# A change to a kernel

A Trainium2 kernel in raw Bass. Each change is traced through the code before it is run; then its result is given, and at the end why.

## The inputs

The reference program's inputs, by name, type and shape:

~~~text
L0_attn_x: float32 [8, 1024, 256]
L0_attn_Wg: float32 [384, 256]
L0_attn_Wi: float32 [384, 256]
L0_attn_conv_w: float32 [384, 1, 4]
L0_attn_conv_b: float32 [384]
L0_attn_lru_Wi: float32 [384, 384]
L0_attn_lru_bi: float32 [384]
L0_attn_lru_Wg: float32 [384, 384]
L0_attn_lru_bg: float32 [384]
L0_attn_lam: float32 [384]
L0_attn_Wo: float32 [256, 384]
L0_ffn_W_r: float32 [256, 256]
L0_ffn_W_k: float32 [256, 256]
L0_ffn_W_v: float32 [256, 256]
L0_ffn_mu_r: float32 [256]
L0_ffn_mu_k: float32 [256]
~~~

## The kernel

This version passes the check below. Parts that the changes do not touch are left out, as marked.

~~~python
from contextlib import ExitStack
import concourse.bass as bass
from concourse import mybir
ALU = mybir.AluOpType
ACT = mybir.ActivationFunctionType
F32 = mybir.dt.float32
F32R = mybir.dt.float32r
P = 128
T = 512
TT = T // P
TAPS = 4
HALO = TAPS - 1
EPS = 1e-5
PARTS = 2
PT = T // PARTS
WARM_UP = 22
BIAS_STEPS = 3
SETUP_STEPS = 21
def param_columns(D, H):
    kd, kh = D // P, H // P
    at, out = 0, {}
    for name, n in (("conv_w", kh * TAPS), ("conv_b", kh), ("bi", kh), ("bg", kh), ("lam", kh),
# ... lines 23 to 34 left out
def hawk_rwkv_block(nc: bass.Bass, x: bass.AP, weights: bass.AP, params: bass.AP, out: bass.AP, D, H):
    NTOK = x.shape[0]
    GROUPS = NTOK // T
    SEQS = GROUPS // 2
    KD, KH = D // P, H // P
    PCOL, _ = param_columns(D, H)
    WCOL, WTOTAL = weight_columns(D, H)
    assert T == 512 and KD == 2 and KH == 3 and GROUPS % 2 == 0 and WTOTAL == 4 * KH * T
    x_groups = x.rearrange("(g j p) d -> g p j d", p=P, j=TT)
    out_groups = out.rearrange("(g j p) d -> g p j d", p=P, j=TT)
    with ExitStack() as ctx:
        def sb(name, shape, dt=F32):
            return ctx.enter_context(nc.sbuf_tensor(name, shape, dt))
        def sem(name):
            return ctx.enter_context(nc.semaphore(name))
        def sems(name, n):
            return [sem(f"{name}{k}") for k in range(n)]
        psA = ctx.enter_context(nc.psum_tensor("psA", [P, KH, T], F32))
        psB = ctx.enter_context(nc.psum_tensor("psB", [P, KH, T], F32))
        psC = ctx.enter_context(nc.psum_tensor("psC", [P, KD, T], F32))
        psV = psA[:, 0:KD, :].rearrange("p a (b d) -> p (a b) d", d=D)
        psCt = psC[:, :, :].rearrange("p a (b d) -> p (a b) d", d=D)
        w_hi = sb("w_hi", [P, WTOTAL], F32R)
        w_lo = sb("w_lo", [P, WTOTAL], F32R)
        par = sb("par", [P, params.shape[1]])
# ... lines 60 to 62 left out
        half_c = sb("half_c", [P, KH])
        full_c = sb("full_c", [P, KH])
        sp = sb("sp", [P, 8, KH])
        beta_bias = sb("beta_bias", [P, 1])
        minus_half = sb("minus_half", [P, TT])
        x_in = [sb(f"x_in{k}", [P, TT, D]) for k in range(2)]
# ... lines 69 to 73 left out
        tanh_r = sb("tanh_r", [P, TT, D])
        acc = [sb(f"acc{k}", [P, TT, D]) for k in range(2)]
# ... lines 76 to 85 left out
        ksq_hi = sb("ksq_hi", [P, KD, T], F32R)
        ksq_lo = sb("ksq_lo", [P, KD, T], F32R)
# ... lines 88 to 91 left out
        hb = [sb(f"hb{k}", [P, KH, T]) for k in range(2)]
        a2 = sb("a2", [P, KH, T])
        alpha = sb("alpha", [P, KH, T])
        z = [sb(f"z{k}", [P, KH, T]) for k in range(2)]
        z_hi = sb("z_hi", [P, KH, T], F32R)
        z_lo = sb("z_lo", [P, KH, T], F32R)
        h_last = sb("h_last", [P, KH])
        stage = [z[0], z[1], hb[0], hb[1]]
        SLAB = KH * T
        W_V_COLUMNS = (WCOL["W_v"][0], WCOL["W_v"][0] + WCOL["W_v"][1] * WCOL["W_v"][2])
        def scaled_parts(lo, hi):
            a, b = W_V_COLUMNS
            return [(lo, a, 1.0), (a, b, 0.5), (b, hi, 1.0)] if lo < a < b < hi else [(lo, hi, 1.0)]
        def pcol(name, k=0, n=1):
            at = PCOL[name][0]
            return par[:, at + k:at + k + n]
        def weight(tile, name, k, a, b):
            at, _, n = WCOL[name]
            return tile[:, at + k * n + a:at + k * n + b]
        w_loaded = sems("w_loaded", 4)
        p_loaded = sem("p_loaded")
        w_hi_ready = sem("w_hi_ready")
        w_lo_ready = sems("w_lo_ready", 4)
        w_v_lo_ready = sem("w_v_lo_ready")
        setup_dve = sem("setup_dve")
        setup_act = sem("setup_act")
        setup_pool = sem("setup_pool")
        x_first = sems("x_first", TT)
        x_loaded = sems("x_loaded", 2)
        out_stored = sems("out_stored", 2)
        stats_ready = sem("stats_ready")
# ... lines 123 to 156 left out
        rg_taken = sems("rg_taken", KH)
        alpha_ready = sem("alpha_ready")
# ... lines 159 to 163 left out
        z_ready = sem("z_ready")
        z_hi_ready = sem("z_hi_ready")
        z_lo_ready = sem("z_lo_ready")
        v_ready = sem("v_ready")
        v_taken = sem("v_taken")
        resid_added = sem("resid_added")
        o_ready = sem("o_ready")
        out_ready = sem("out_ready")
        end_beta = sem("end_beta")
        end_xb = sem("end_xb")
        end_h = sem("end_h")
        end_z = sem("end_z")
        end_z_hi = sem("end_z_hi")
        end_z_lo = sem("end_z_lo")
        end_o = sem("end_o")
        end_out = sem("end_out")
        end_stored = sem("end_stored")
        def for_all_groups(eng, step):
            step(0, 0, 0, 0, False)
            step(1, 0, 1, 1, False)
            with eng.Fori(1, SEQS - 1) as seq:
                step(seq * 2, seq, 0, 2, False)
                step(seq * 2 + 1, seq, 1, 2, False)
            step(GROUPS - 2, SEQS - 1, 0, 2, False)
            step(GROUPS - 1, SEQS - 1, 1, 2, True)
        block = ctx.enter_context(nc.Block())
        @block.sync
        def _(sp_eng):
            def load_x(g, odd):
                sp_eng.dma_start(x_in[odd][:, :, :],
                                 x_groups[bass.ds(g, 1)].rearrange("g p j d -> (g p) j d")
                                 ).then_inc(x_loaded[odd], 16)
            def store(g, odd):
                sp_eng.wait_ge(out_ready, g + 1)
                sp_eng.dma_start(out_groups[bass.ds(g, 1)].rearrange("g p j d -> (g p) j d"),
                                 acc[odd][:, :, :]).then_inc(out_stored[odd], 16)
            for j in range(TT):
                sp_eng.dma_start(x_in[0][:, j, :], x[j * P:(j + 1) * P, :]).then_inc(x_first[j], 16)
            for k in range(4):
                sp_eng.dma_start(stage[k][:, :, :].rearrange("p a b -> p (a b)"),
                                 weights[:, k * SLAB:(k + 1) * SLAB]).then_inc(w_loaded[k], 16)
            load_x(1, 1)
            def step(g, seq, odd, ago, last):
                if not (isinstance(g, int) and g + 2 >= GROUPS):
                    sp_eng.wait_ge(resid_added, g + 1)
                    load_x(g + 2, odd)
                if ago:
                    store(g - 1, 1 - odd)
            for_all_groups(sp_eng, step)
            for n in range(PARTS):
                sp_eng.wait_ge(end_out, n + 1)
                tiles = slice(n * TT // PARTS, (n + 1) * TT // PARTS)
                sp_eng.dma_start(out_groups[GROUPS - 1][:, tiles, :], acc[1][:, tiles, :]).then_inc(end_stored, 16)
            sp_eng.wait_ge(out_stored[0], 16 * SEQS)
            sp_eng.wait_ge(out_stored[1], 16 * (SEQS - 1))
            sp_eng.wait_ge(end_stored, 16 * PARTS)
        @block.tensor
        def _(pe):
            def product(dst, name, m, rhs_hi, rhs_lo, lo_sem, count):
                _, K, _ = WCOL[name]
# ... lines 224 to 227 left out
                if lo_sem is not None:
                    pe.wait_ge(lo_sem, count)
                for k in range(K):
                    mm = nc.tensor.matmul(dst, weight(w_hi, name, k, a, b), rhs_lo[:, k, :],
                                          start=False, stop=(k == K - 1))
                return mm
            def product_by_token(dst, name, lhs_hi, lhs_lo, tiles=range(TT)):
                _, K, n = WCOL[name]
                for j in tiles:
                    t = slice(j * P, (j + 1) * P)
                    for k in range(K):
                        nc.tensor.matmul(dst[:, j, :], lhs_hi[:, k, t], weight(w_hi, name, k, 0, n),
                                         start=(k == 0), stop=False)
                        nc.tensor.matmul(dst[:, j, :], lhs_hi[:, k, t], weight(w_lo, name, k, 0, n),
                                         start=False, stop=False)
                    for k in range(K):
                        mm = nc.tensor.matmul(dst[:, j, :], lhs_lo[:, k, t], weight(w_hi, name, k, 0, n),
                                              start=False, stop=(k == K - 1))
                return mm
            def transpose_input(g, first):
                if not first:
                    pe.wait_ge(xn_ready, g)
                    pe.wait_ge(r_taken, g)
                for j in range(TT):
                    if first:
                        pe.wait_ge(xn_first[j], 1)
                    for k in range(KD):
                        mm = nc.tensor.transpose(psC[:, k, j * P:(j + 1) * P], xn[:, j, k * P:(k + 1) * P],
                                                 ident[:, :])
                mm.then_inc(xt_ready, 1)
            def project(g):
                pe.wait_ge(z_hi_ready, g + 1)
                pe.wait_ge(z_lo_ready, g + 1)
                product_by_token(psCt, "Wo", z_hi, z_lo).then_inc(o_ready, 1)
# ... lines 262 to 264 left out
            transpose_input(0, True)
            def step(g, seq, odd, ago, last):
                if not ago:
                    pe.wait_ge(w_lo_ready[0], 1)
                pe.wait_ge(xt_hi_ready, g + 1)
                if ago:
                    pe.wait_ge(v_taken, g)
                    pe.wait_ge(ig_taken[KH - 1], g)
                for c in range(KH):
                    product(psA[:, c, :], "Wi", c, xt_hi, xt_lo, xt_lo_ready if c == 0 else None, g + 1
                            ).then_inc(u_ready[c], 1)
                pe.wait_ge(xk_hi_ready, g + 1)
                if ago >= 2:
                    pe.wait_ge(out_ready, g - 1)
                for c in range(KD):
                    mm = product(psC[:, c, :], "W_k", c, xk_hi, xk_lo, xk_lo_ready if c == 0 else None, g + 1)
                mm.then_inc(k_ready, 1)
                if not ago:
                    pe.wait_ge(w_lo_ready[1], 1)
                if ago:
                    pe.wait_ge(rg_taken[KH - 1], g)
                for c in range(KH):
                    mm = product(psB[:, c, :], "Wg", c, xt_hi, xt_lo, None, 0)
                mm.then_inc(gate_ready, 1)
                pe.wait_ge(xr_hi_ready, g + 1)
                pe.wait_ge(xr_lo_ready, g + 1)
                pe.wait_ge(k_taken, g + 1)
                product_by_token(psCt, "W_r", xr_hi, xr_lo).then_inc(r_ready, 1)
                if not ago:
                    pe.wait_ge(w_lo_ready[2], 1)
                for c in range(KH):
                    pe.wait_ge(y_hi_ready[c], g + 1)
                    pe.wait_ge(u_taken[c], g + 1)
                for c in range(KH):
                    product(psA[:, c, :], "lru_Wi", c, y_hi, y_lo, y_lo_ready if c == 0 else None, g + 1
                            ).then_inc(ig_ready[c], 1)
                if not last:
                    transpose_input(g + 1, False)
                if not ago:
                    pe.wait_ge(w_lo_ready[3], 1)
                pe.wait_ge(gate_taken, g + 1)
                for c in range(KH):
                    product(psB[:, c, :], "lru_Wg", c, y_hi, y_lo, None, 0).then_inc(rg_ready[c], 1)
                if not ago:
                    pe.wait_ge(w_v_lo_ready, 1)
                pe.wait_ge(ksq_lo_ready, g + 1)
                pe.wait_ge(ig_taken[KD - 1], g + 1)
                product_by_token(psV, "W_v", ksq_hi, ksq_lo).then_inc(v_ready, 1)
                if ago:
                    if last:
                        pe.wait_ge(r_taken, g + 1)
                    else:
                        pe.wait_ge(xt_taken, g + 2)
                    project(g - 1)
            for_all_groups(pe, step)
            pe.wait_ge(out_ready, GROUPS - 1)
            for n in range(PARTS):
                pe.wait_ge(end_z_hi, n + 1)
                pe.wait_ge(end_z_lo, n + 1)
                product_by_token(psCt, "Wo", z_hi, z_lo, range(n * TT // PARTS, (n + 1) * TT // PARTS)
                                 ).then_inc(end_o, 1)
        @block.scalar
        def _(act):
            def round_weights(k):
                act.wait_ge(w_loaded[k], 16)
                lo, hi = k * SLAB, (k + 1) * SLAB
                raw = stage[k][:, :, :].rearrange("p a b -> p (a b)")
                for a, b, scale in scaled_parts(lo, hi):
                    last = nc.scalar.activation(w_hi[:, a:b], raw[:, a - lo:b - lo], ACT.Copy, scale=scale)
                last.then_inc(w_hi_ready, 1)
            act.dma_start(par[:, :], params).then_inc(p_loaded, 16)
            act.wait_ge(setup_dve, 1)
            nc.scalar.activation(sp[:, 1, :], sp[:, 0, :], ACT.Exp).then_inc(setup_act, 1)
            round_weights(0)
            def take_transposed(g, first):
# ... lines 340 to 357 left out
            def step(g, seq, odd, ago, last):
# ... lines 359 to 370 left out
                nc.scalar.activation(ksq[:, :, :], psC[:, :, :], ACT.Relu).then_inc(k_taken, 1)
                act.wait_ge(k_taken, g + 1)
                if ago:
                    act.wait_ge(v_ready, g)
                nc.scalar.activation(ksq_hi[:, :, :], ksq[:, :, :], ACT.Square)
                nc.scalar.activation(ksq[:, :, :], ksq[:, :, :], ACT.Square).then_inc(ksq_ready, 1)
                act.wait_ge(gate_ready, g + 1)
                if not ago:
                    act.wait_ge(w_lo_ready[0], 1)
                elif ago >= 2:
                    act.wait_ge(z_lo_ready, g - 1)
                else:
                    act.wait_ge(w_lo_ready[1], 1)
                nc.scalar.activation(z[odd][:, :, :], psB[:, :, :], ACT.Gelu).then_inc(gate_taken, 1)
                act.wait_ge(r_ready, g + 1)
                if ago:
                    act.wait_ge(v_taken, g)
                nc.scalar.activation(tanh_r[:, :, :], psCt, ACT.Tanh, scale=0.5).then_inc(r_taken, 1)
                if ago >= 2:
                    act.wait_ge(z_ready, g - 1)
                elif ago:
                    act.wait_ge(w_lo_ready[3], 1)
                    act.wait_ge(w_v_lo_ready, 1)
                else:
# ... lines 395 to 406 left out
                for c in range(KH):
                    act.wait_ge(rg_ready[c], g + 1)
                    nc.scalar.activation(a2[:, c, :], psB[:, c, :], ACT.Tanh, scale=0.5,
                                         bias=half_bg[:, c:c + 1]).then_inc(rg_taken[c], 1)
                    act.wait_ge(rg_taken[c], g + 1)
                    nc.scalar.activation(alpha[:, c, :], a2[:, c, :], ACT.Exp, scale=half_c[:, c:c + 1],
                                         bias=half_c[:, c:c + 1])
                    e = nc.scalar.activation(a2[:, c, :], a2[:, c, :], ACT.Exp, scale=full_c[:, c:c + 1],
                                             bias=full_c[:, c:c + 1])
                e.then_inc(alpha_ready, 1)
                if not last:
                    make_beta(g)
            act.wait_ge(setup_dve, BIAS_STEPS)
            act.wait_ge(setup_pool, 4)
            for_all_groups(act, step)
            act.wait_ge(alpha_ready, GROUPS)
            for n in range(PARTS):
                t = slice(n * PT, (n + 1) * PT)
                nc.scalar.activation(a2[:, :, t], a2[:, :, t], ACT.Sqrt, bias=beta_bias[:, 0:1],
                                     scale=-0.25 * (1 - 2.0 ** -24)).then_inc(end_beta, 1)
            act.wait_ge(o_ready, GROUPS - 1)
            for n in range(PARTS):
                t = slice(n * PT, (n + 1) * PT)
                act.wait_ge(end_z, n + 1)
                nc.scalar.activation(z_hi[:, :, t], z[1][:, :, t], ACT.Copy).then_inc(end_z_hi, 1)
        @block.vector
        def _(dve):
            done = [0]
            def after(ins):
                done[0] += 1
                ins.then_inc(setup_dve, 1)
                dve.wait_ge(setup_dve, done[0])
            V = nc.vector
            def stats_of(g, seq, odd, first=False):
                if not first:
                    dve.wait_ge(x_loaded[odd], (seq + odd) * 16)
                for j in range(TT):
                    if first:
                        dve.wait_ge(x_first[j], 16)
                    e = V.bn_stats(stats[:, j, :], x_in[odd][:, j, :])
                e.then_inc(stats_ready, 1)
            def aggregate(g):
                for j in range(TT):
                    e = V.bn_aggr(mean_var[:, j, :], stats[:, j, :])
                e.then_inc(mean_ready, 1)
                dve.wait_ge(mean_ready, g + 1)
                V.tensor_scalar(var_eps[:, :], mean_var[:, :, 1], EPS, None, ALU.add).then_inc(vareps_ready, 1)
# ... lines 454 to 471 left out
                    V.tensor_copy(u[:, :, 0:HALO], u[:, :, T:T + HALO]).then_inc(u_halo, 1)
                else:
                    V.memset(u[:, :, 0:HALO], 0.0).then_inc(u_halo, 1)
            def mix(g, odd, first):
                dve.wait_ge(xt_taken, g + 1)
                V.tensor_tensor(xt_lo[:, :, :], xt[:, :, 1:1 + T], xt_hi[:, :, :].bitcast(F32), ALU.subtract
                                ).then_inc(xt_lo_ready, 1)
                if not first:
                    dve.wait_ge(xr_lo_ready, g)
                V.tensor_tensor(xr[:, :, :], xt[:, :, 1:1 + T], xt[:, :, 0:T], ALU.subtract).then_inc(diff_ready, 1)
                dve.wait_ge(diff_ready, g + 1)
                if not first:
                    dve.wait_ge(xk_lo_ready, g)
                for k in range(KD):
                    V.scalar_tensor_tensor(out=xk[:, k, :], in0=xr[:, k, :], scalar=pcol("mu_k", k),
                                           in1=xt[:, k, 0:T], op0=ALU.mult, op1=ALU.add).then_inc(xk_ready[k], 1)
                for k in range(KD):
                    V.scalar_tensor_tensor(out=xr[:, k, :], in0=xr[:, k, :], scalar=pcol("mu_r", k),
                                           in1=xt[:, k, 0:T], op0=ALU.mult, op1=ALU.add).then_inc(xr_ready[k], 1)
                if not first:
                    dve.wait_ge(k_ready, g)
                    dve.wait_ge(r_ready, g)
                for k in range(KD):
                    dve.wait_ge(xk_ready[k], g + 1)
                V.tensor_copy(xk_hi[:, :, :], xk[:, :, :]).then_inc(xk_hi_ready, 1)
                if first:
                    dve.wait_ge(xk_hi_ready, 1)
                    V.tensor_tensor(xk_lo[:, :, :], xk[:, :, :], xk_hi[:, :, :].bitcast(F32), ALU.subtract
                                    ).then_inc(xk_lo_ready, 1)
                for k in range(KD):
                    dve.wait_ge(xr_ready[k], g + 1)
                V.tensor_copy(xr_hi[:, :, :], xr[:, :, :]).then_inc(xr_hi_ready, 1)
                set_xt_halo(1 - odd)
# ... lines 505 to 517 left out
            def recur(g, seq, odd):
# ... lines 519 to 529 left out
                V.tensor_tensor(z[odd][:, :, :], z[odd][:, :, :], hb[odd][:, :, :], ALU.mult).then_inc(z_ready, 1)
            def finish(g, odd):
                dve.wait_ge(o_ready, g + 1)
                dve.wait_ge(resid_added, g + 1)
                V.tensor_tensor(acc[odd][:, :, :], psCt, acc[odd][:, :, :], ALU.add).then_inc(out_ready, 1)
            def derive_decay():
                dve.wait_ge(setup_act, 1)
                after(V.tensor_scalar(sp[:, 2, :], sp[:, 1, :], 2.0, None, ALU.add))
                after(V.reciprocal(sp[:, 3, :], sp[:, 2, :]))
                after(V.tensor_tensor(sp[:, 4, :], sp[:, 1, :], sp[:, 3, :], ALU.mult))
                after(V.tensor_tensor(sp[:, 5, :], sp[:, 4, :], sp[:, 4, :], ALU.mult))
                TERMS = 9
                after(V.tensor_scalar(sp[:, 6, :], sp[:, 5, :], 1.0 / (2 * TERMS + 1), None, ALU.mult))
                for n in range(TERMS - 1, 0, -1):
                    after(V.scalar_tensor_tensor(out=sp[:, 6, :], in0=sp[:, 6, :], scalar=1.0 / (2 * n + 1),
                                                 in1=sp[:, 5, :], op0=ALU.add, op1=ALU.mult))
                after(V.scalar_tensor_tensor(out=sp[:, 7, :], in0=sp[:, 6, :], scalar=1.0, in1=sp[:, 4, :],
                                             op0=ALU.add, op1=ALU.mult))
                after(V.tensor_scalar(sp[:, 6, :], lam, 0.0, None, ALU.max))
                after(V.scalar_tensor_tensor(out=sp[:, 2, :], in0=sp[:, 7, :], scalar=2.0, in1=sp[:, 6, :],
                                             op0=ALU.mult, op1=ALU.add))
                after(V.tensor_scalar(half_c[:, :], sp[:, 2, :], -4.0, None, ALU.mult))
                after(V.tensor_scalar(full_c[:, :], sp[:, 2, :], -8.0, None, ALU.mult))
                assert done[0] == SETUP_STEPS
            def split_weights(k, a, b, scale, ready):
                dve.wait_ge(w_hi_ready, k + 1)
                raw = stage[k][:, :, :].rearrange("p a b -> p (a b)")
                V.scalar_tensor_tensor(out=w_lo[:, a:b], in0=raw[:, a - k * SLAB:b - k * SLAB], scalar=scale,
                                       in1=w_hi[:, a:b].bitcast(F32), op0=ALU.mult, op1=ALU.subtract
                                       ).then_inc(ready, 1)
            set_xt_halo(0)
            set_u_halo(0)
            dve.wait_ge(p_loaded, 16)
            lam = pcol("lam", 0, KH)
            after(V.scalar_tensor_tensor(out=sp[:, 0, :], in0=lam, scalar=-1.0, in1=lam, op0=ALU.mult, op1=ALU.min))
            after(V.tensor_scalar(half_bi[:, :], pcol("bi", 0, KH), 0.5, None, ALU.mult))
            after(V.tensor_scalar(half_bg[:, :], pcol("bg", 0, KH), 0.5, None, ALU.mult))
            assert done[0] == BIAS_STEPS
            stats_of(0, 0, 0, first=True)
            dve.wait_ge(stats_ready, 1)
            aggregate(0)
            normalise(0, 0, True)
            split_weights(0, 0, SLAB, 1.0, w_lo_ready[0])
            mix(0, 0, True)
            def step(g, seq, odd, ago, last):
                convolve_tap(g, 2)
                if ago and not last:
                    stats_of(g + 1, seq + odd, 1 - odd)
                convolve_tap(g, 1)
                convolve_tap(g, 0)
                if ago:
                    dve.wait_ge(rg_ready[KH - 1], g)
                for c in range(KH):
                    dve.wait_ge(conv_tap[0][c], g + 1)
                    V.tensor_copy(y_hi[:, c, :], y[:, c, :]).then_inc(y_hi_ready[c], 1)
                if ago and not last:
                    dve.wait_ge(stats_ready, g + 2)
                for c in range(KH):
                    dve.wait_ge(y_hi_ready[c], g + 1)
                    e = V.tensor_tensor(y_lo[:, c, :], y[:, c, :], y_hi[:, c, :].bitcast(F32), ALU.subtract)
                e.then_inc(y_lo_ready, 1)
                if not ago:
                    split_weights(3, *W_V_COLUMNS, 0.5, w_v_lo_ready)
                    stats_of(g + 1, seq + odd, 1 - odd)
                    dve.wait_ge(stats_ready, g + 2)
                if not last:
                    set_u_halo(1 - odd)
                    aggregate(g + 1)
                if ago:
                    gate_input(g - 1, 1 - odd)
                if not last:
                    normalise(g + 1, 1 - odd, False)
                if ago:
                    recur(g - 1, seq + (odd - 1), 1 - odd)
                else:
                    derive_decay()
                dve.wait_ge(ig_taken[KH - 1], g + 1)
                V.scalar_tensor_tensor(out=hb[odd][:, :, :], in0=hb[odd][:, :, :], scalar=1.0, in1=y[:, :, :],
                                       op0=ALU.add, op1=ALU.mult).then_inc(iy_ready, 1)
                if not last:
                    mix(g + 1, 1 - odd, False)
                dve.wait_ge(v_ready, g + 1)
                dve.wait_ge(r_taken, g + 1)
                if ago >= 2:
                    dve.wait_ge(out_stored[odd], seq * 16)
                V.scalar_tensor_tensor(out=acc[odd][:, :, :], in0=tanh_r[:, :, :], scalar=1.0, in1=psV,
                                       op0=ALU.add, op1=ALU.mult).then_inc(v_taken, 1)
                if ago and not last:
                    finish(g - 1, 1 - odd)
            for_all_groups(dve, step)
            dve.wait_ge(h_last_ready, SEQS)
            dve.wait_ge(iy_ready, GROUPS)
            dve.wait_ge(gate_taken, GROUPS)
            for n in range(PARTS):
                t = slice(n * PT, (n + 1) * PT)
                dve.wait_ge(end_beta, n + 1)
                V.tensor_tensor(hb[1][:, :, t], hb[1][:, :, t], a2[:, :, t], ALU.mult).then_inc(end_xb, 1)
                dve.wait_ge(end_xb, n + 1)
                for c in range(KH):
                    before = hb[1][:, c, n * PT - 1:n * PT] if n else h_last[:, c:c + 1]
                    e = V.tensor_tensor_scan(hb[1][:, c, t], alpha[:, c, t], hb[1][:, c, t], before,
                                             ALU.mult, ALU.add)
                e.then_inc(end_h, 1)
                dve.wait_ge(end_h, n + 1)
                V.tensor_tensor(z[1][:, :, t], z[1][:, :, t], hb[1][:, :, t], ALU.mult).then_inc(end_z, 1)
                if n == 0:
                    finish(GROUPS - 2, 0)
            dve.wait_ge(resid_added, GROUPS)
            for n in range(PARTS):
                tiles = slice(n * TT // PARTS, (n + 1) * TT // PARTS)
                dve.wait_ge(end_o, n + 1)
                V.tensor_tensor(acc[1][:, tiles, :], psCt[:, tiles, :], acc[1][:, tiles, :], ALU.add
                                ).then_inc(end_out, 1)
        @block.gpsimd
        def _(pool):
            G = nc.gpsimd
# ... lines 646 to 664 left out
            def split_xr(g, first):
                pool.wait_ge(xr_hi_ready, g + 1)
                if not first:
                    pool.wait_ge(r_ready, g)
                G.tensor_tensor(xr_lo[:, :, :], xr[:, :, :], xr_hi[:, :, :].bitcast(F32), ALU.subtract
                                ).then_inc(xr_lo_ready, 1)
            def split_z(g, odd, first):
                pool.wait_ge(z_hi_ready, g + 1)
                if not first:
                    pool.wait_ge(o_ready, g)
                G.tensor_tensor(z_lo[:, :, :], z[odd][:, :, :], z_hi[:, :, :].bitcast(F32), ALU.subtract
                                ).then_inc(z_lo_ready, 1)
            inverse_std(0, True)
            for k in (1, 2, 3):
                pool.wait_ge(w_hi_ready, k + 1)
                lo, hi = k * SLAB, (k + 1) * SLAB
                raw = stage[k][:, :, :].rearrange("p a b -> p (a b)")
                for a, b, scale in scaled_parts(lo, hi):
                    if scale == 1.0:
                        e = G.tensor_tensor(w_lo[:, a:b], raw[:, a - lo:b - lo], w_hi[:, a:b].bitcast(F32),
                                            ALU.subtract)
                e.then_inc(w_lo_ready[k], 1)
                if k == 1:
                    split_xr(0, True)
            def step(g, seq, odd, ago, last):
                if not last:
                    inverse_std(g + 1, False)
                pool.wait_ge(ksq_ready, g + 1)
                G.tensor_tensor(ksq_lo[:, :, :], ksq[:, :, :], ksq_hi[:, :, :].bitcast(F32), ALU.subtract
                                ).then_inc(ksq_lo_ready, 1)
                if ago:
                    split_z(g - 1, 1 - odd, ago < 2)
                if not last:
                    split_xk(g + 1, False)
                pool.wait_ge(v_taken, g + 1)
                G.tensor_tensor(acc[odd][:, :, :], acc[odd][:, :, :], x_in[odd][:, :, :], ALU.add
                                ).then_inc(resid_added, 1)
                if not last:
                    split_xr(g + 1, False)
            for_all_groups(pool, step)
            pool.wait_ge(o_ready, GROUPS - 1)
            for n in range(PARTS):
                t = slice(n * PT, (n + 1) * PT)
                pool.wait_ge(end_z_hi, n + 1)
                G.tensor_tensor(z_lo[:, :, t], z[1][:, :, t], z_hi[:, :, t].bitcast(F32), ALU.subtract
                                ).then_inc(end_z_lo, 1)
def kernel(L0_attn_x, L0_attn_Wg, L0_attn_Wi, L0_attn_conv_w, L0_attn_conv_b, L0_attn_lru_Wi, L0_attn_lru_bi,
           L0_attn_lru_Wg, L0_attn_lru_bg, L0_attn_lam, L0_attn_Wo, L0_ffn_W_r, L0_ffn_W_k, L0_ffn_W_v,
# ... lines 713 to 717 left out
    B, S, D = x.shape
    H = np.asarray(L0_attn_Wg).shape[0]
# ... lines 720 to 722 left out
    def by_channel(v, n):
        return np.asarray(v).reshape(-1, P, n).transpose(1, 0, 2).reshape(P, -1)
# ... lines 725 to 737 left out
    args = [nc.dram_tensor(n, a.shape, mybir.dt.from_np(a.dtype), kind="ExternalInput").ap()
            for n, a in arrays.items()]
    args.append(nc.dram_tensor("out", (B * S, D), F32, kind="ExternalOutput").ap())
# ... lines 741 to 744 left out
~~~

## The check

Each version is built for the chip and then run in the instruction-level simulator with its race detector on. The run must end, and the outputs must be finite and agree with the reference within bounds. A version can fail by a data race, a semaphore race, a deadlock, NaN or inf, wrong values, a read of memory that it has not written, or a refusal by the build. The simulator fills memory that was never written with NaN and refuses most reads of bytes that still belong to an earlier tile. The race detector takes semaphore waits and drains, with what follows from them, as order. Queue order serves between TensorE's matmuls and transposes, except in the row-tile case below; on another engine it does not order a compute instruction's write after an earlier compute instruction's read, whatever the distance. It also counts as data races, when nothing orders them, two engines on one PSUM bank and 32-partition quadrant, reads included; two matmuls from different row tiles of one tiling mode into one bank and quadrant; and two Pool instructions in which different Q7 cores both read or both write the same 16 partitions, the cores being counted from each operand's start partition. A wait on an engine's compute instruction covers its earlier compute instructions. Most reads of SBUF or PSUM bytes last written under another tensor's name are refused, padding included.

## Change 1, to the kernel above

~~~diff
--- before.py
+++ after.py
@@ -8,12 +8,13 @@
 P = 128
 T = 512
 TT = T // P
+HALF = TT // 2
 TAPS = 4
 HALO = TAPS - 1
 EPS = 1e-5
-PARTS = 2
-PT = T // PARTS
+END_TILES = (0, 1, 2, 3, 4)
 WARM_UP = 22
+LOG1P_TERMS = 9
 BIAS_STEPS = 3
 SETUP_STEPS = 21
 def param_columns(D, H):
@@ -53,6 +54,7 @@
         psB = ctx.enter_context(nc.psum_tensor("psB", [P, KH, T], F32))
         psC = ctx.enter_context(nc.psum_tensor("psC", [P, KD, T], F32))
         psV = psA[:, 0:KD, :].rearrange("p a (b d) -> p (a b) d", d=D)
+        psBt = psB[:, 0:KD, :].rearrange("p a (b d) -> p (a b) d", d=D)
         psCt = psC[:, :, :].rearrange("p a (b d) -> p (a b) d", d=D)
         w_hi = sb("w_hi", [P, WTOTAL], F32R)
         w_lo = sb("w_lo", [P, WTOTAL], F32R)
@@ -98,6 +100,7 @@
         h_last = sb("h_last", [P, KH])
         stage = [z[0], z[1], hb[0], hb[1]]
         SLAB = KH * T
+        WI_END = WCOL["W_k"][0]
         W_V_COLUMNS = (WCOL["W_v"][0], WCOL["W_v"][0] + WCOL["W_v"][1] * WCOL["W_v"][2])
         def scaled_parts(lo, hi):
             a, b = W_V_COLUMNS
@@ -110,13 +113,15 @@
             return tile[:, at + k * n + a:at + k * n + b]
         w_loaded = sems("w_loaded", 4)
         p_loaded = sem("p_loaded")
+        wi_hi_ready = sem("wi_hi_ready")
+        wi_lo_ready = sem("wi_lo_ready")
         w_hi_ready = sem("w_hi_ready")
         w_lo_ready = sems("w_lo_ready", 4)
         w_v_lo_ready = sem("w_v_lo_ready")
         setup_dve = sem("setup_dve")
         setup_act = sem("setup_act")
         setup_pool = sem("setup_pool")
-        x_first = sems("x_first", TT)
+        x_first = sems("x_first", 2)
         x_loaded = sems("x_loaded", 2)
         out_stored = sems("out_stored", 2)
         stats_ready = sem("stats_ready")
@@ -164,11 +169,13 @@
         z_ready = sem("z_ready")
         z_hi_ready = sem("z_hi_ready")
         z_lo_ready = sem("z_lo_ready")
-        v_ready = sem("v_ready")
-        v_taken = sem("v_taken")
+        v_ready = sems("v_ready", 2)
+        v_taken = sems("v_taken", 2)
         resid_added = sem("resid_added")
         o_ready = sem("o_ready")
         out_ready = sem("out_ready")
+        end_alpha = sem("end_alpha")
+        end_a2 = sem("end_a2")
         end_beta = sem("end_beta")
         end_xb = sem("end_xb")
         end_h = sem("end_h")
@@ -186,6 +193,9 @@
                 step(seq * 2 + 1, seq, 1, 2, False)
             step(GROUPS - 2, SEQS - 1, 0, 2, False)
             step(GROUPS - 1, SEQS - 1, 1, 2, True)
+        part_tiles = [slice(a, b) for a, b in zip(END_TILES, END_TILES[1:])]
+        part_tokens = [slice(t.start * P, t.stop * P) for t in part_tiles]
+        PARTS = len(part_tiles)
         block = ctx.enter_context(nc.Block())
         @block.sync
         def _(sp_eng):
@@ -197,8 +207,9 @@
                 sp_eng.wait_ge(out_ready, g + 1)
                 sp_eng.dma_start(out_groups[bass.ds(g, 1)].rearrange("g p j d -> (g p) j d"),
                                  acc[odd][:, :, :]).then_inc(out_stored[odd], 16)
-            for j in range(TT):
-                sp_eng.dma_start(x_in[0][:, j, :], x[j * P:(j + 1) * P, :]).then_inc(x_first[j], 16)
+            for n in range(2):
+                sp_eng.dma_start(x_in[0][:, n * HALF:(n + 1) * HALF, :],
+                                 x_groups[0][:, n * HALF:(n + 1) * HALF, :]).then_inc(x_first[n], 16)
             for k in range(4):
                 sp_eng.dma_start(stage[k][:, :, :].rearrange("p a b -> p (a b)"),
                                  weights[:, k * SLAB:(k + 1) * SLAB]).then_inc(w_loaded[k], 16)
@@ -210,9 +221,8 @@
                 if ago:
                     store(g - 1, 1 - odd)
             for_all_groups(sp_eng, step)
-            for n in range(PARTS):
+            for n, tiles in enumerate(part_tiles):
                 sp_eng.wait_ge(end_out, n + 1)
-                tiles = slice(n * TT // PARTS, (n + 1) * TT // PARTS)
                 sp_eng.dma_start(out_groups[GROUPS - 1][:, tiles, :], acc[1][:, tiles, :]).then_inc(end_stored, 16)
             sp_eng.wait_ge(out_stored[0], 16 * SEQS)
             sp_eng.wait_ge(out_stored[1], 16 * (SEQS - 1))
@@ -231,7 +241,7 @@
                     mm = nc.tensor.matmul(dst, weight(w_hi, name, k, a, b), rhs_lo[:, k, :],
                                           start=False, stop=(k == K - 1))
                 return mm
-            def product_by_token(dst, name, lhs_hi, lhs_lo, tiles=range(TT)):
+            def product_by_token(dst, name, lhs_hi, lhs_lo, tiles=range(TT), lo_sem=None, count=0):
                 _, K, n = WCOL[name]
                 for j in tiles:
                     t = slice(j * P, (j + 1) * P)
@@ -240,6 +250,8 @@
                                          start=(k == 0), stop=False)
                         nc.tensor.matmul(dst[:, j, :], lhs_hi[:, k, t], weight(w_lo, name, k, 0, n),
                                          start=False, stop=False)
+                    if lo_sem is not None:
+                        pe.wait_ge(lo_sem, count)
                     for k in range(K):
                         mm = nc.tensor.matmul(dst[:, j, :], lhs_lo[:, k, t], weight(w_hi, name, k, 0, n),
                                               start=False, stop=(k == K - 1))
@@ -265,14 +277,17 @@
             transpose_input(0, True)
             def step(g, seq, odd, ago, last):
                 if not ago:
-                    pe.wait_ge(w_lo_ready[0], 1)
+                    pe.wait_ge(wi_lo_ready, 1)
                 pe.wait_ge(xt_hi_ready, g + 1)
                 if ago:
-                    pe.wait_ge(v_taken, g)
                     pe.wait_ge(ig_taken[KH - 1], g)
                 for c in range(KH):
+                    if ago and c < 2:
+                        pe.wait_ge(v_taken[c], g)
                     product(psA[:, c, :], "Wi", c, xt_hi, xt_lo, xt_lo_ready if c == 0 else None, g + 1
                             ).then_inc(u_ready[c], 1)
+                if not ago:
+                    pe.wait_ge(w_lo_ready[0], 1)
                 pe.wait_ge(xk_hi_ready, g + 1)
                 if ago >= 2:
                     pe.wait_ge(out_ready, g - 1)
@@ -309,7 +324,9 @@
                     pe.wait_ge(w_v_lo_ready, 1)
                 pe.wait_ge(ksq_lo_ready, g + 1)
                 pe.wait_ge(ig_taken[KD - 1], g + 1)
-                product_by_token(psV, "W_v", ksq_hi, ksq_lo).then_inc(v_ready, 1)
+                for n in range(2):
+                    product_by_token(psV, "W_v", ksq_hi, ksq_lo, range(n * HALF, (n + 1) * HALF)
+                                     ).then_inc(v_ready[n], 1)
                 if ago:
                     if last:
                         pe.wait_ge(r_taken, g + 1)
@@ -317,11 +334,10 @@
                         pe.wait_ge(xt_taken, g + 2)
                     project(g - 1)
             for_all_groups(pe, step)
-            pe.wait_ge(out_ready, GROUPS - 1)
-            for n in range(PARTS):
+            pe.wait_ge(rg_taken[KD - 1], GROUPS)
+            for n, tiles in enumerate(part_tiles):
                 pe.wait_ge(end_z_hi, n + 1)
-                pe.wait_ge(end_z_lo, n + 1)
-                product_by_token(psCt, "Wo", z_hi, z_lo, range(n * TT // PARTS, (n + 1) * TT // PARTS)
+                product_by_token(psBt, "Wo", z_hi, z_lo, range(tiles.start, tiles.stop), end_z_lo, n + 1
                                  ).then_inc(end_o, 1)
         @block.scalar
         def _(act):
@@ -329,8 +345,12 @@
                 act.wait_ge(w_loaded[k], 16)
                 lo, hi = k * SLAB, (k + 1) * SLAB
                 raw = stage[k][:, :, :].rearrange("p a b -> p (a b)")
+                if k == 0:
+                    nc.scalar.activation(w_hi[:, 0:WI_END], raw[:, 0:WI_END], ACT.Copy).then_inc(wi_hi_ready, 1)
+                    lo = WI_END
                 for a, b, scale in scaled_parts(lo, hi):
-                    last = nc.scalar.activation(w_hi[:, a:b], raw[:, a - lo:b - lo], ACT.Copy, scale=scale)
+                    last = nc.scalar.activation(w_hi[:, a:b], raw[:, a - k * SLAB:b - k * SLAB], ACT.Copy,
+                                                scale=scale)
                 last.then_inc(w_hi_ready, 1)
             act.dma_start(par[:, :], params).then_inc(p_loaded, 16)
             act.wait_ge(setup_dve, 1)
@@ -371,11 +391,12 @@
                 nc.scalar.activation(ksq[:, :, :], psC[:, :, :], ACT.Relu).then_inc(k_taken, 1)
                 act.wait_ge(k_taken, g + 1)
                 if ago:
-                    act.wait_ge(v_ready, g)
+                    act.wait_ge(v_ready[1], g)
                 nc.scalar.activation(ksq_hi[:, :, :], ksq[:, :, :], ACT.Square)
                 nc.scalar.activation(ksq[:, :, :], ksq[:, :, :], ACT.Square).then_inc(ksq_ready, 1)
                 act.wait_ge(gate_ready, g + 1)
                 if not ago:
+                    act.wait_ge(wi_lo_ready, 1)
                     act.wait_ge(w_lo_ready[0], 1)
                 elif ago >= 2:
                     act.wait_ge(z_lo_ready, g - 1)
@@ -384,7 +405,7 @@
                 nc.scalar.activation(z[odd][:, :, :], psB[:, :, :], ACT.Gelu).then_inc(gate_taken, 1)
                 act.wait_ge(r_ready, g + 1)
                 if ago:
-                    act.wait_ge(v_taken, g)
+                    act.wait_ge(v_taken[1], g)
                 nc.scalar.activation(tanh_r[:, :, :], psCt, ACT.Tanh, scale=0.5).then_inc(r_taken, 1)
                 if ago >= 2:
                     act.wait_ge(z_ready, g - 1)
@@ -409,24 +430,25 @@
                     nc.scalar.activation(a2[:, c, :], psB[:, c, :], ACT.Tanh, scale=0.5,
                                          bias=half_bg[:, c:c + 1]).then_inc(rg_taken[c], 1)
                     act.wait_ge(rg_taken[c], g + 1)
-                    nc.scalar.activation(alpha[:, c, :], a2[:, c, :], ACT.Exp, scale=half_c[:, c:c + 1],
-                                         bias=half_c[:, c:c + 1])
-                    e = nc.scalar.activation(a2[:, c, :], a2[:, c, :], ACT.Exp, scale=full_c[:, c:c + 1],
-                                             bias=full_c[:, c:c + 1])
-                e.then_inc(alpha_ready, 1)
+                    e = nc.scalar.activation(alpha[:, c, :], a2[:, c, :], ACT.Exp, scale=half_c[:, c:c + 1],
+                                             bias=half_c[:, c:c + 1])
+                    if last:
+                        e.then_inc(end_alpha, 1)
+                    else:
+                        e = nc.scalar.activation(a2[:, c, :], a2[:, c, :], ACT.Exp, scale=full_c[:, c:c + 1],
+                                                 bias=full_c[:, c:c + 1])
                 if not last:
+                    e.then_inc(alpha_ready, 1)
                     make_beta(g)
             act.wait_ge(setup_dve, BIAS_STEPS)
             act.wait_ge(setup_pool, 4)
             for_all_groups(act, step)
-            act.wait_ge(alpha_ready, GROUPS)
-            for n in range(PARTS):
-                t = slice(n * PT, (n + 1) * PT)
+            act.wait_ge(end_a2, KH)
+            for t in part_tokens:
                 nc.scalar.activation(a2[:, :, t], a2[:, :, t], ACT.Sqrt, bias=beta_bias[:, 0:1],
                                      scale=-0.25 * (1 - 2.0 ** -24)).then_inc(end_beta, 1)
             act.wait_ge(o_ready, GROUPS - 1)
-            for n in range(PARTS):
-                t = slice(n * PT, (n + 1) * PT)
+            for n, t in enumerate(part_tokens):
                 act.wait_ge(end_z, n + 1)
                 nc.scalar.activation(z_hi[:, :, t], z[1][:, :, t], ACT.Copy).then_inc(end_z_hi, 1)
         @block.vector
@@ -441,8 +463,8 @@
                 if not first:
                     dve.wait_ge(x_loaded[odd], (seq + odd) * 16)
                 for j in range(TT):
-                    if first:
-                        dve.wait_ge(x_first[j], 16)
+                    if first and j % HALF == 0:
+                        dve.wait_ge(x_first[j // HALF], 16)
                     e = V.bn_stats(stats[:, j, :], x_in[odd][:, j, :])
                 e.then_inc(stats_ready, 1)
             def aggregate(g):
@@ -472,13 +494,14 @@
                     V.tensor_copy(u[:, :, 0:HALO], u[:, :, T:T + HALO]).then_inc(u_halo, 1)
                 else:
                     V.memset(u[:, :, 0:HALO], 0.0).then_inc(u_halo, 1)
-            def mix(g, odd, first):
+            def begin_mix(g, first):
                 dve.wait_ge(xt_taken, g + 1)
                 V.tensor_tensor(xt_lo[:, :, :], xt[:, :, 1:1 + T], xt_hi[:, :, :].bitcast(F32), ALU.subtract
                                 ).then_inc(xt_lo_ready, 1)
                 if not first:
                     dve.wait_ge(xr_lo_ready, g)
                 V.tensor_tensor(xr[:, :, :], xt[:, :, 1:1 + T], xt[:, :, 0:T], ALU.subtract).then_inc(diff_ready, 1)
+            def mix(g, odd, first):
                 dve.wait_ge(diff_ready, g + 1)
                 if not first:
                     dve.wait_ge(xk_lo_ready, g)
@@ -532,17 +555,21 @@
                 dve.wait_ge(o_ready, g + 1)
                 dve.wait_ge(resid_added, g + 1)
                 V.tensor_tensor(acc[odd][:, :, :], psCt, acc[odd][:, :, :], ALU.add).then_inc(out_ready, 1)
-            def derive_decay():
+            def log1p_terms(lo, hi):
+                for n in range(hi, lo - 1, -1):
+                    if n == LOG1P_TERMS:
+                        after(V.tensor_scalar(sp[:, 6, :], sp[:, 5, :], 1.0 / (2 * n + 1), None, ALU.mult))
+                    else:
+                        after(V.scalar_tensor_tensor(out=sp[:, 6, :], in0=sp[:, 6, :], scalar=1.0 / (2 * n + 1),
+                                                     in1=sp[:, 5, :], op0=ALU.add, op1=ALU.mult))
+            def begin_decay():
                 dve.wait_ge(setup_act, 1)
                 after(V.tensor_scalar(sp[:, 2, :], sp[:, 1, :], 2.0, None, ALU.add))
                 after(V.reciprocal(sp[:, 3, :], sp[:, 2, :]))
                 after(V.tensor_tensor(sp[:, 4, :], sp[:, 1, :], sp[:, 3, :], ALU.mult))
                 after(V.tensor_tensor(sp[:, 5, :], sp[:, 4, :], sp[:, 4, :], ALU.mult))
-                TERMS = 9
-                after(V.tensor_scalar(sp[:, 6, :], sp[:, 5, :], 1.0 / (2 * TERMS + 1), None, ALU.mult))
-                for n in range(TERMS - 1, 0, -1):
-                    after(V.scalar_tensor_tensor(out=sp[:, 6, :], in0=sp[:, 6, :], scalar=1.0 / (2 * n + 1),
-                                                 in1=sp[:, 5, :], op0=ALU.add, op1=ALU.mult))
+            def end_decay():
+                log1p_terms(1, LOG1P_TERMS)
                 after(V.scalar_tensor_tensor(out=sp[:, 7, :], in0=sp[:, 6, :], scalar=1.0, in1=sp[:, 4, :],
                                              op0=ALU.add, op1=ALU.mult))
                 after(V.tensor_scalar(sp[:, 6, :], lam, 0.0, None, ALU.max))
@@ -552,7 +579,6 @@
                 after(V.tensor_scalar(full_c[:, :], sp[:, 2, :], -8.0, None, ALU.mult))
                 assert done[0] == SETUP_STEPS
             def split_weights(k, a, b, scale, ready):
-                dve.wait_ge(w_hi_ready, k + 1)
                 raw = stage[k][:, :, :].rearrange("p a b -> p (a b)")
                 V.scalar_tensor_tensor(out=w_lo[:, a:b], in0=raw[:, a - k * SLAB:b - k * SLAB], scalar=scale,
                                        in1=w_hi[:, a:b].bitcast(F32), op0=ALU.mult, op1=ALU.subtract
@@ -562,14 +588,17 @@
             dve.wait_ge(p_loaded, 16)
             lam = pcol("lam", 0, KH)
             after(V.scalar_tensor_tensor(out=sp[:, 0, :], in0=lam, scalar=-1.0, in1=lam, op0=ALU.mult, op1=ALU.min))
+            stats_of(0, 0, 0, first=True)
+            dve.wait_ge(stats_ready, 1)
+            aggregate(0)
             after(V.tensor_scalar(half_bi[:, :], pcol("bi", 0, KH), 0.5, None, ALU.mult))
             after(V.tensor_scalar(half_bg[:, :], pcol("bg", 0, KH), 0.5, None, ALU.mult))
             assert done[0] == BIAS_STEPS
-            stats_of(0, 0, 0, first=True)
-            dve.wait_ge(stats_ready, 1)
-            aggregate(0)
+            begin_decay()
             normalise(0, 0, True)
-            split_weights(0, 0, SLAB, 1.0, w_lo_ready[0])
+            dve.wait_ge(wi_hi_ready, 1)
+            split_weights(0, 0, WI_END, 1.0, wi_lo_ready)
+            begin_mix(0, True)
             mix(0, 0, True)
             def step(g, seq, odd, ago, last):
                 convolve_tap(g, 2)
@@ -589,6 +618,7 @@
                     e = V.tensor_tensor(y_lo[:, c, :], y[:, c, :], y_hi[:, c, :].bitcast(F32), ALU.subtract)
                 e.then_inc(y_lo_ready, 1)
                 if not ago:
+                    dve.wait_ge(w_hi_ready, 4)
                     split_weights(3, *W_V_COLUMNS, 0.5, w_v_lo_ready)
                     stats_of(g + 1, seq + odd, 1 - odd)
                     dve.wait_ge(stats_ready, g + 2)
@@ -602,43 +632,51 @@
                 if ago:
                     recur(g - 1, seq + (odd - 1), 1 - odd)
                 else:
-                    derive_decay()
+                    end_decay()
                 dve.wait_ge(ig_taken[KH - 1], g + 1)
                 V.scalar_tensor_tensor(out=hb[odd][:, :, :], in0=hb[odd][:, :, :], scalar=1.0, in1=y[:, :, :],
                                        op0=ALU.add, op1=ALU.mult).then_inc(iy_ready, 1)
-                if not last:
-                    mix(g + 1, 1 - odd, False)
-                dve.wait_ge(v_ready, g + 1)
+                if last:
+                    for c in range(KH):
+                        dve.wait_ge(end_alpha, c + 1)
+                        V.tensor_tensor(a2[:, c, :], alpha[:, c, :], alpha[:, c, :], ALU.mult).then_inc(end_a2, 1)
+                else:
+                    begin_mix(g + 1, False)
+                    if ago:
+                        mix(g + 1, 1 - odd, False)
                 dve.wait_ge(r_taken, g + 1)
                 if ago >= 2:
                     dve.wait_ge(out_stored[odd], seq * 16)
-                V.scalar_tensor_tensor(out=acc[odd][:, :, :], in0=tanh_r[:, :, :], scalar=1.0, in1=psV,
-                                       op0=ALU.add, op1=ALU.mult).then_inc(v_taken, 1)
-                if ago and not last:
+                for n in range(2):
+                    tiles = slice(n * HALF, (n + 1) * HALF)
+                    dve.wait_ge(v_ready[n], g + 1)
+                    V.scalar_tensor_tensor(out=acc[odd][:, tiles, :], in0=tanh_r[:, tiles, :], scalar=1.0,
+                                           in1=psV[:, tiles, :], op0=ALU.add, op1=ALU.mult
+                                           ).then_inc(v_taken[n], 1)
+                if not ago:
+                    mix(g + 1, 1 - odd, False)
+                elif not last:
                     finish(g - 1, 1 - odd)
             for_all_groups(dve, step)
             dve.wait_ge(h_last_ready, SEQS)
             dve.wait_ge(iy_ready, GROUPS)
             dve.wait_ge(gate_taken, GROUPS)
-            for n in range(PARTS):
-                t = slice(n * PT, (n + 1) * PT)
+            for n, t in enumerate(part_tokens):
                 dve.wait_ge(end_beta, n + 1)
                 V.tensor_tensor(hb[1][:, :, t], hb[1][:, :, t], a2[:, :, t], ALU.mult).then_inc(end_xb, 1)
                 dve.wait_ge(end_xb, n + 1)
                 for c in range(KH):
-                    before = hb[1][:, c, n * PT - 1:n * PT] if n else h_last[:, c:c + 1]
+                    before = hb[1][:, c, t.start - 1:t.start] if n else h_last[:, c:c + 1]
                     e = V.tensor_tensor_scan(hb[1][:, c, t], alpha[:, c, t], hb[1][:, c, t], before,
                                              ALU.mult, ALU.add)
                 e.then_inc(end_h, 1)
                 dve.wait_ge(end_h, n + 1)
                 V.tensor_tensor(z[1][:, :, t], z[1][:, :, t], hb[1][:, :, t], ALU.mult).then_inc(end_z, 1)
-                if n == 0:
-                    finish(GROUPS - 2, 0)
+            finish(GROUPS - 2, 0)
             dve.wait_ge(resid_added, GROUPS)
-            for n in range(PARTS):
-                tiles = slice(n * TT // PARTS, (n + 1) * TT // PARTS)
+            for n, tiles in enumerate(part_tiles):
                 dve.wait_ge(end_o, n + 1)
-                V.tensor_tensor(acc[1][:, tiles, :], psCt[:, tiles, :], acc[1][:, tiles, :], ALU.add
+                V.tensor_tensor(acc[1][:, tiles, :], psBt[:, tiles, :], acc[1][:, tiles, :], ALU.add
                                 ).then_inc(end_out, 1)
         @block.gpsimd
         def _(pool):
@@ -675,14 +713,13 @@
                 G.tensor_tensor(z_lo[:, :, :], z[odd][:, :, :], z_hi[:, :, :].bitcast(F32), ALU.subtract
                                 ).then_inc(z_lo_ready, 1)
             inverse_std(0, True)
-            for k in (1, 2, 3):
+            for k in range(4):
                 pool.wait_ge(w_hi_ready, k + 1)
-                lo, hi = k * SLAB, (k + 1) * SLAB
                 raw = stage[k][:, :, :].rearrange("p a b -> p (a b)")
-                for a, b, scale in scaled_parts(lo, hi):
+                for a, b, scale in scaled_parts(k * SLAB if k else WI_END, (k + 1) * SLAB):
                     if scale == 1.0:
-                        e = G.tensor_tensor(w_lo[:, a:b], raw[:, a - lo:b - lo], w_hi[:, a:b].bitcast(F32),
-                                            ALU.subtract)
+                        e = G.tensor_tensor(w_lo[:, a:b], raw[:, a - k * SLAB:b - k * SLAB],
+                                            w_hi[:, a:b].bitcast(F32), ALU.subtract)
                 e.then_inc(w_lo_ready[k], 1)
                 if k == 1:
                     split_xr(0, True)
@@ -696,15 +733,14 @@
                     split_z(g - 1, 1 - odd, ago < 2)
                 if not last:
                     split_xk(g + 1, False)
-                pool.wait_ge(v_taken, g + 1)
+                pool.wait_ge(v_taken[1], g + 1)
                 G.tensor_tensor(acc[odd][:, :, :], acc[odd][:, :, :], x_in[odd][:, :, :], ALU.add
                                 ).then_inc(resid_added, 1)
                 if not last:
                     split_xr(g + 1, False)
             for_all_groups(pool, step)
             pool.wait_ge(o_ready, GROUPS - 1)
-            for n in range(PARTS):
-                t = slice(n * PT, (n + 1) * PT)
+            for n, t in enumerate(part_tokens):
                 pool.wait_ge(end_z_hi, n + 1)
                 G.tensor_tensor(z_lo[:, :, t], z[1][:, :, t], z_hi[:, :, t].bitcast(F32), ALU.subtract
                                 ).then_inc(end_z_lo, 1)
~~~

### Trace

1. Hunks in order.
- Constants: HALF=2, END_TILES=(0,1,2,3,4), LOG1P_TERMS; PARTS and PT go.
- New view psBt over psB banks 0-1.
- WI_END; semaphores wi_hi_ready, wi_lo_ready; x_first cut to 2; v_ready and v_taken become pairs; end_alpha, end_a2.
- part_tiles and part_tokens; PARTS becomes 4.
- SP: x arrives in two halves; four tail stores.
- PE: lo wait inside product_by_token; Wi waits on wi_lo_ready and v_taken[c]; W_v signals in halves; the tail Wo product goes to psB and its out_ready wait is replaced by rg_taken.
- ACT: Wi columns rounded first; in the last group the second Exp is dropped; tail loops over part_tokens.
- DVE: stats by halves, begin_mix split from mix, decay split, a2 = alpha*alpha in the last group, gating in halves, first mix moved later, finish(GROUPS-2) moved after the tail loop, tail add reads psBt.
- Pool: also splits slab 0 from WI_END; waits on v_taken[1]; four tail parts.

2. x_first. Two DMAs of tiles 0-1 and 2-3 raise x_first[0] and x_first[1] to 16. stats_of waits at j=0 on [0] and at j=2 on [1]. Every j is covered by the wait at or before it.

3. Does the setup count still hold? One step, then half_bi and half_bg give 3, matching BIAS_STEPS. begin_decay adds 4; end_decay adds 9 terms, then sp7, the max, sp2, half_c and full_c: 5. 3+4+9+5=21=SETUP_STEPS. begin_decay waits for setup_act 1, from the ACT Exp, which needs only setup_dve 1. No cycle.

4. Slab 0. ACT rounds 0:WI_END and raises wi_hi_ready, then rounds the rest and raises w_hi_ready. DVE waits on wi_hi_ready before writing w_lo[0:WI_END]; Pool waits w_hi_ready 1 for the rest. `raw[:, a - k * SLAB:b - k * SLAB]` is right after lo moved. PE waits wi_lo_ready before Wi and w_lo_ready[0] before W_k. The column order sits in weight_columns, which is left out. z[0] is stage[0]: Gelu in group 0 waits on both wi_lo_ready and w_lo_ready[0], so both readers of the raw slab have ended. split_weights lost its wait, but `dve.wait_ge(w_hi_ready, 4)` stands before the slab 3 call.

5. Can the moved mix(1) block group 0? DVE runs begin_mix(1), then waits r_taken 1 and v_ready[0], v_ready[1] at 1. W_v on PE needs ksq_lo_ready 1, which Pool raises before split_xk(1); split_xk (left out) follows it and presumably consumes mix(1), while W_v does not. mix(1) then follows the gating in DVE's program order. The printed waits form no cycle.

6. W_v halves. psV tiles 0-1 fill psA bank 0, tiles 2-3 bank 1, since D=256 and a bank holds 512 fp32. DVE reads bank 0 after v_ready[0] while PE writes bank 1: separate banks. The next group writes Wi c=0 after v_taken[0] and c=1 after v_taken[1]; c=2 is guarded by `pe.wait_ge(ig_taken[KH - 1], g)`. ACT waits v_ready[1] before rewriting ksq_hi, which covers both halves on PE. tanh_r waits v_taken[1], the later DVE read. Pool's acc add does likewise.

7. Last group's alpha. For c=0..2 ACT writes a2 by Tanh, waits rg_taken[c], reads it in Exp to alpha and raises end_alpha. DVE waits c+1 and writes a2[c] = alpha². ACT's Sqrt waits end_a2 ≥ 3. The dropped Exp had doubled scale and bias, so the square is the same quantity. alpha_ready's last increment is gone, and so is the printed wait for GROUPS. DVE's tail scan reads alpha after these end_alpha waits. Closed.

8. Removed `pe.wait_ge(out_ready, GROUPS - 1)`: it protected psC from finish(GROUPS-2). The tail now writes psB banks 0-1, last read by ACT Tanh for c=0,1 of the last group; rg_taken[1] ≥ GROUPS covers both, and the Gelu read precedes on ACT. psC keeps group GROUPS-2's product until finish reads it after o_ready. That is sound.

9. Tail order in psB: does a part still own a bank? In the version before, PARTS=2, so part n held tiles 2n and 2n+1, exactly bank n. Now part_tiles are 0:1, 1:2, 2:3, 3:4. psBt tile j is 256 fp32, 1 KiB. Tile 0 is bytes 0-1023 of bank 0 and tile 1 is bytes 1024-2047 of the same bank; tiles 2 and 3 share bank 1.

10. Running PE: part 0 waits end_z_hi 1, writes bank 0, its lo products after end_z_lo 1, and raises end_o to 1. Part 1 waits `pe.wait_ge(end_z_hi, n + 1)` = 2, then writes bank 0 again, its lo products after end_z_lo 2. No wait of PE depends on end_out or on a DVE tail add.

11. Running DVE: all four end_z increments, finish(GROUPS-2), resid_added GROUPS, then for n=0 `dve.wait_ge(end_o, n + 1)` = 1, and a read of psBt[:, 0:1, :], bank 0, all four quadrants. end_o ≥ 1 says only that part 0 has landed. Does DVE's place after its end_z increments order the read after PE's part 1? That would need a wait on end_o 2, or on something following part 1. finish waits o_ready GROUPS-1, from before the tail. resid_added comes from Pool's group step, before its tail. Nothing does.

12. Does anything order part 1 after the read? end_z 2 is raised before the read, and end_z_hi and end_z_lo follow from it on ACT and Pool. The read itself releases only SP's store through end_out. So PE's write of tile 1 and DVE's read of tile 0 are unordered in one bank and quadrant. The Trainium skill's PSUM page states that disjoint columns of one bank still collide, reads included, and its rule is to guard by bank × quadrant. Tiles 2 and 3 repeat this in bank 1.

13. Does start on tile 1 harm tile 0? `start=(k == 0)` clears bits over the bank, not data, and tile 0's group is complete by then; values would survive. The fault is the conflict alone.

14. Remaining tail: z_hi and z_lo parts are disjoint token slices; the lo products wait end_z_lo n+1 through lo_sem. The `before` column t.start-1 belongs to the prior part, and end_h is waited on. Stores wait end_out n+1. These hold.

15. Weighing: setup, halves and alpha changes close on printed lines. The tail's quarter parts put two parts in each PSUM bank with no wait between PE's write of the second and DVE's read of the first. No unseen line enters the tail. The forecast is a data race, as a PSUM bank conflict on psB.

Verdict before the run: it fails with a data race (chance of passing: 4 in 100).

### Result

The version failed with a data race.

~~~text
PsumBankConflict: PSUM bank conflict (core 0): DVE READ(psB) and the earlier PE WRITE(psB) both use PSUM bank 3, partitions 0-31, and nothing orders them: the earlier instruction is PE instruction #3108 and engine DVE is only synchronized with PE instructions through #3099.
Prior Instruction I-1474 :  PE Matmult out=[dt.float32@psB_set+256:[[1536, 128], [1, 256]]] in=[dt.float32r@w_hi_set+5888:[[6144, 128], [1, 256]], dt.float32r@z_lo_set+1152:[[1536, 128], [1, 128]]] start_tensor_calc=False stop_tensor_calc=True tile_size=(128, 128) tile_position=(0, 0)  update:S[end_o]++1
Current Instruction I-2518 : DVE TensorTensor wait:S[end_o]>=1 out=[dt.float32@acc1_set:[[1024, 128], [1, 256]]] in=[dt.float32@psB_set:[[1536, 128], [1, 256]], dt.float32@acc1_set:[[1024, 128], [1, 256]]] op=AluOpType.add  update:S[end_out]++1
~~~

## Trying a fix

Steps 11 and 12 found this. The PE Matmult writes psB+256, tile 1, in bank 3, psB's first bank; the DVE add reads psB+0, tile 0, after S[end_o]>=1 only. The read must wait for both parts of its bank; tiles 2 and 3 need end_o 4.

~~~diff
--- before.py
+++ after.py
@@ -676,5 +676,5 @@
             dve.wait_ge(resid_added, GROUPS)
             for n, tiles in enumerate(part_tiles):
-                dve.wait_ge(end_o, n + 1)
+                dve.wait_ge(end_o, (n // HALF + 1) * HALF)
                 V.tensor_tensor(acc[1][:, tiles, :], psBt[:, tiles, :], acc[1][:, tiles, :], ALU.add
                                 ).then_inc(end_out, 1)
~~~

The counts become 2, 2, 4, 4, so each read follows every tail write to its bank, while parts 2 and 3 write the other bank. PE waits on nothing from these adds, so no cycle arises, and four increments satisfy the last count. The four parts and stores stay. The failing read was DVE's first tail add, so only the final adds and stores remain unseen; wrong values are the residual risk. Chance of passing: 92 in 100.

The patched version passed the check.

The pass confirms that DVE's tail adds are now ordered after both writes to their bank; it was not run on a chip. The patch cures the fault and keeps four parts. It gives up adding and storing tile 0 or 2 before the next tile's product ends. Making PE wait on `end_out` before parts 1 and 3 is the other place. "only the final adds and stores remain unseen" is too narrow: the failing message shows no PE write of parts 2 and 3. The count for tiles 2 and 3 was not tested alone.

## Why change 1 failed

The rule is the skill's PSUM page and the check: disjoint columns of a bank collide, reads included, so two engines are guarded by bank and quadrant. Before the change each of two parts filled a whole bank of psC, so waiting for the part was waiting for its bank.

On a chip overlap raises PSUM_COLLISION and can return wrong data (not run).

The trace in hindsight. The forecast was right. Steps 9 to 12 decided it, and they hold. The message names that very pair, and its #3099 and #3108, nine apart, agree with the `end_o` count: a part of one tile has nine matmuls. Step 5 rests partly on a guess about the left-out `split_xk` ("presumably consumes mix(1)"), and step 4 leaves the column order to the left-out `weight_columns`; the patched version keeps both parts and passes, which settles neither on a chip. The second pair, in tiles 2 and 3, was named too; no message shows it, and in the patched version both of its adds wait for `end_o` 4.

To carry over. When a PSUM product is split into smaller parts that one engine writes while another drains, count the bytes of each part against the 2 KiB bank, and check that waits order each part's drain against the other engine's writes of every part in the same bank and quadrant, even at disjoint columns.
